# A change to a kernel

A Trainium2 kernel in Tile. Each change is traced through the code before it is run; then its result is given, and at the end why.

## The kernel

This version passes the check below.

~~~python
from contextlib import ExitStack
import concourse.bass as bass
import concourse.tile as tile
from concourse import mybir
from concourse.bass import ts
from concourse.masks import make_identity
from concourse._compat import with_exitstack
F32 = mybir.dt.float32
AF = mybir.ActivationFunctionType
ALU = mybir.AluOpType
AX = mybir.AxisListType
P = 128
N_HEADS = 16
TOP_K = 2
LN_EPS = 1e-5
DIV_EPS = 1e-8
@with_exitstack
def layer_kernel(
    ctx: ExitStack,
    tc: tile.TileContext,
    x: bass.AP,
    wqT: bass.AP,
    wkT: bass.AP,
    wvT: bass.AP,
    woT: bass.AP,
    bq: bass.AP,
    bk: bass.AP,
    bv: bass.AP,
    w_router: bass.AP,
    ebias: bass.AP,
    w_gate: bass.AP,
    w_up: bass.AP,
    w_down: bass.AP,
    a_gate: bass.AP,
    b_gate: bass.AP,
    a_up: bass.AP,
    b_up: bass.AP,
    a_down: bass.AP,
    b_down: bass.AP,
    out: bass.AP,
):
    nc = tc.nc
    PSUM = bass.MemoryType.PSUM
    DRAM = bass.MemoryType.DRAM
    EN = mybir.EngineType
    ctx.enter_context(tc.manual_schedule(engines={EN.PE, EN.DVE, EN.Activation, EN.Pool}))
    NT, D = x.shape
    DFF = w_gate.shape[1]
    E = w_router.shape[1]
    LR = a_gate.shape[1]
    RANK = LR // (E + 1)
    ER = E * RANK
    SCALE = 1.0 / RANK
    DK = D // N_HEADS
    HPC = P // DK
    NC = D // P
    NTILE = NT // P
    TB = 512
    TPB = TB // P
    NBATCH = 2
    TPBATCH = NTILE // NBATCH
    BT = NT // NBATCH
    FULL = DFF // P
    NP = FULL // 2
    REST = DFF - FULL * P
    RC = slice(FULL * P, DFF)
    SG = P // 32
    HD = D // 2
    UT = TB // 2
    NQ = UT // P
    NPQ = NC // 2
    def by_chunk(w):
        return w.rearrange("(c p) n -> p c n", p=P)
    def pool(stack, name, bufs=1, **k):
        return stack.enter_context(tc.tile_pool(name=name, bufs=bufs, reuse_waits="tile", **k))
    const = pool(ctx, "const")
    dram = ctx.enter_context(tc.tile_pool(name="dram", bufs=1, space=DRAM))
    slots = pool(ctx, "slots")
    def slot(k, shape, name):
        return slots.tile([P, *shape], F32, tag=f"s{k}", name=name)
    h_dram = [[dram.tile([2, P, 4, UT], F32, name=f"h_dram{b}_{j}") for j in range(NP)] for b in range(NBATCH)]
    r_dram = [dram.tile([2, REST, 2, UT], F32, name=f"r_dram{b}") for b in range(NBATCH)]
    q_dram = [[dram.tile([2, P, 4, UT], F32, name=f"q_dram{b}_{j}") for j in range(NPQ)] for b in range(NBATCH)]
    kvo_dram = [dram.tile([P, NC, D], F32, name=f"kvo_dram{b}") for b in range(NBATCH)]
    ffn_stack = ExitStack()
    ffn = pool(ffn_stack, "ffn")
    xnT = [[slot(2 * b + i, [2, BT], f"xnT{b}_{i}") for i in range(2)] for b in range(NBATCH)]
    def xt(b, c, cols):
        return xnT[b][c // 2][:, c % 2, cols]
    p2_stack = ExitStack()
    p2 = pool(p2_stack, "p2")
    p2w = pool(p2_stack, "p2w", bufs=2)
    p1_stack = ExitStack()
    p1 = pool(p1_stack, "p1", side="right")
    p1w = pool(p1_stack, "p1w", bufs=2, side="right")
    ident = const.tile([P, P], F32, name="ident")
    make_identity(nc, ident)
    x_sb = {}
    x_ring = slot(9, [4, D], "x_ring")
    def load_x(i):
        x_sb[i] = x_ring[:, i % 4, :]
        nc.sync.dma_start(out=x_sb[i], in_=x[ts(i, P), :])
    wk_sb = p1.tile([P, NC, D + E], F32, name="wk_sb")
    load_x(0)
    load_x(1)
    nc.scalar.dma_start(out=wk_sb[:, :, D:], in_=by_chunk(w_router))
    bk_sb = p1.tile([P, D], F32, name="bk_sb")
    nc.scalar.dma_start(out=bk_sb, in_=bk.partition_broadcast(P))
    for c in range(NC):
        nc.sync.dma_start(out=wk_sb[:, c, 0:D], in_=wkT[ts(c, P), :])
    load_x(2)
    load_x(3)
    a_in = p1.tile([P, NC, 2, LR], F32, name="a_in")
    for i, a in enumerate((a_gate, a_up)):
        nc.sync.dma_start(out=a_in[:, :, i, :], in_=by_chunk(a))
    ad_sb = const.tile([P, FULL + 1, LR], F32, name="ad_sb")
    nc.sync.dma_start(out=ad_sb[:, 0:FULL, :], in_=by_chunk(a_down[0 : FULL * P, :]))
    nc.sync.dma_start(out=ad_sb[0:REST, FULL, :], in_=a_down[RC, :])
    eb_sb = p2.tile([P, E], F32, name="eb_sb")
    nc.sync.dma_start(out=eb_sb, in_=ebias.partition_broadcast(P))
    bv_sb = p1.tile([P, NC], F32, name="bv_sb")
    with nc.allow_non_contiguous_dma("one column for each chunk"):
        nc.sync.dma_start(out=bv_sb, in_=bv.rearrange("(c p) -> p c", p=P))
    bq_sb = p2.tile([P, NC], F32, name="bq_sb")
    nc.sync.dma_start(out=bq_sb, in_=bq)
    n_sa = 2 * NC + FULL + 1
    n_sat = (n_sa + SG - 1) // SG
    sat = const.tile([P, n_sat, P], F32, name="sat")
    sa = p2.tile([P, n_sat * SG, 32], F32, name="sa")
    ones = p1.tile([P, P], F32, name="ones")
    nc.gpsimd.memset(ones, 1.0)
    ksd = []
    for b in range(NBATCH):
        t = p2.tile([P, 2, NC, 32], F32, name=f"ksd{b}")
        nc.gpsimd.memset(t, 0.0)
        ksd.append(t)
    nc.gpsimd.memset(sa, 0.0)
    agu_sb = p2.tile([P, NC, 2 * ER], F32, name="agu_sb")
    def gather_factors():
        for i in range(2):
            nc.gpsimd.tensor_copy(sa[:, i * NC : (i + 1) * NC, 0:RANK], a_in[:, :, i, ER:LR])
            nc.gpsimd.tensor_copy(agu_sb[:, :, i * ER : (i + 1) * ER], a_in[:, :, i, 0:ER])
        nc.gpsimd.tensor_copy(sa[:, 2 * NC : 2 * NC + FULL, 0:RANK], ad_sb[:, 0:FULL, ER:LR])
        nc.gpsimd.tensor_copy(sa[0:REST, 2 * NC + FULL, 0:RANK], ad_sb[0:REST, FULL, ER:LR])
    before = p2.tile([P, E, E], F32, name="before")
    nc.gpsimd.memset(before, 0.0)
    for e in range(1, E):
        nc.gpsimd.memset(before[:, e, 0:e], 1.0)
    spread = p2.tile([P, 2, P], F32, name="spread")
    def make_spread():
        for c in range(SG):
            rows = slice(c * 32, (c + 1) * 32)
            for g in range(2):
                nc.gpsimd.tensor_copy(
                    spread[rows, g, :].rearrange("p (h k) -> p h k", k=DK),
                    ident[rows, :]
                    .rearrange("p (c h j) -> p c h j", h=HPC, j=32 // HPC)[:, c, :, 4 * g : 4 * g + 1]
                    .to_broadcast([32, HPC, DK]),
                )
    mv = p1.tile([P, NTILE, nc.vector.BN_AGGR_DIM], F32, name="mv")
    rstd = p1.tile([P, NTILE], F32, name="rstd")
    wT = [const.tile([P, BT], F32, name=f"wT{b}") for b in range(NBATCH)]
    psum1 = ExitStack()
    ps_kv_pool = pool(psum1, "ps_kv", space=PSUM)
    ps_pool = [pool(psum1, "ps1", bufs=4, space=PSUM)]
    def bank(name, shape=None):
        return ps_pool[0].tile(shape or [P, TB], F32, tag="ps", name=name)
    def stats(first, n):
        for i in range(first, first + n):
            st = p1w.tile([P, nc.vector.BN_STATS_DIM], F32, tag="st", name=f"st{i}")
            nc.vector.bn_stats(out=st, in_=x_sb[i])
            nc.vector.bn_aggr(out=mv[:, i, :], in_=st)
        sl = slice(first, first + n)
        ve = p1w.tile([P, TPB], F32, tag="ve", name=f"ve{first}")[:, 0:n]
        nc.vector.tensor_scalar_add(ve, mv[:, sl, 1], LN_EPS)
        sd = p1w.tile([P, TPB], F32, tag="sd", name=f"sd{first}")[:, 0:n]
        nc.scalar.activation(sd, ve, AF.Sqrt)
        r0 = p1w.tile([P, TPB], F32, tag="r0", name=f"r0{first}")[:, 0:n]
        nc.vector.reciprocal(r0, sd)
        nt = p1w.tile([P, TPB], F32, tag="nt", name=f"nt{first}")[:, 0:n]
        nc.vector.tensor_mul(nt, r0, r0)
        nc.vector.tensor_mul(nt, nt, ve)
        nc.vector.tensor_scalar(nt, nt, -0.5, 1.5, ALU.mult, ALU.add)
        nc.vector.tensor_mul(rstd[:, sl], r0, nt)
    xns = {}
    def norm(i):
        xns[i] = p1w.tile([P, D], F32, tag="xn", name=f"xn{i}", bufs=4)
        nc.vector.tensor_scalar(
            xns[i], x_sb[i], mv[:, i, 0:1], rstd[:, i : i + 1], ALU.subtract, ALU.mult
        )
    def transpose_x(i):
        pt = bank(f"pt{i}", [P, NC, P])
        for c in range(NC):
            nc.tensor.transpose(pt[:, c, :], xns[i][:, ts(c, P)], ident)
        for k in range(2):
            nc.scalar.copy(xnT[i // TPBATCH][k][:, :, ts(i % TPBATCH, P)], pt[:, 2 * k : 2 * k + 2, :])
    lg = {}
    def project_k(i):
        cols = ts(i % TPBATCH, P)
        pk = [bank(f"pk{i}_{s}", [P, HD + s * E]) for s in range(2)]
        for c in range(NC):
            for s in range(2):
                nc.tensor.matmul(
                    pk[s], xt(i // TPBATCH, c, cols), wk_sb[:, c, s * HD : (s + 1) * HD + s * E],
                    start=(c == 0), stop=(c == NC - 1),
                )
        g, t = i // TPB, i % TPB
        if t == 0:
            lg[g] = p2.tile([P, TPB, E], F32, tag="lg", name=f"lg{g}", bufs=2)
        nc.scalar.copy(lg[g][:, t, :], pk[1][:, HD:])
        kt = p1w.tile([P, D], F32, tag="kt", name=f"kt{i}")
        for s in range(2):
            nc.vector.tensor_add(kt[:, ts(s, HD)], pk[s][:, 0:HD], bk_sb[:, ts(s, HD)])
        ek = p1w.tile([P, D], F32, tag="ek", name=f"ek{i}")
        nc.vector.tensor_scalar_min(ek, kt, 0.0)
        nc.scalar.activation(ek, ek, AF.Exp)
        return kt, ek
    def elu_k(kt, ek):
        nc.vector.scalar_tensor_tensor(kt, kt, 0.0, ek, ALU.max, ALU.add)
    def accumulate(i, pg, ksum, xn, kt):
        j = i % TPBATCH
        if j == 0:
            nc.gpsimd.tensor_copy(ksum, kt)
        else:
            nc.gpsimd.tensor_add(ksum, ksum, kt)
        for m in range(NC):
            nc.tensor.matmul(pg[m], xn[:, ts(m, P)], kt, start=(j == 0), stop=(j == TPBATCH - 1))
    class Finish:
        def __init__(self, b, pg, ksum):
            self.b, self.pg, self.ksum = b, pg, ksum
        def copies(self):
            self.gt = slot(7, [NC, D], f"gt{self.b}")
            for m in range(NC):
                nc.scalar.copy(self.gt[:, m, :], self.pg[m])
        def sums(self):
            pr = bank(f"pr{self.b}")
            nc.tensor.matmul(pr, ones, self.ksum, start=True, stop=True)
            self.ksr = p1.tile([P, D], F32, tag="ksr", name=f"ksr{self.b}")
            nc.scalar.copy(self.ksr, pr)
            pc = bank(f"pc{self.b}", [P, NC])
            for c in range(NC):
                nc.tensor.matmul(pc[:, c : c + 1], self.ksum[:, ts(c, P)], ones[:, 0:1], start=True, stop=True)
            for h in range(HPC):
                rows = slice(h * DK, (h + 1) * DK)
                for g in range(2):
                    nc.vector.tensor_copy(
                        ksd[self.b][rows, g, :, 8 * h + 4 * g : 8 * h + 4 * g + 4],
                        pc[rows, :].unsqueeze(2).to_broadcast([DK, NC, 4]),
                    )
        def values(self):
            self.kvd = p1.tile([P, NC, P], F32, tag="kvd", name=f"kvd{self.b}")
            nc.gpsimd.memset(self.kvd, 0.0)
            pv = bank(f"pv{self.b}", [P, NC, P])
            for c in range(NC):
                for m in range(NC):
                    nc.tensor.matmul(
                        pv[:, c, :], wv_sb[:, m, ts(c, P)], self.gt[:, m, ts(c, P)], start=(m == 0), stop=(m == NC - 1)
                    )
            for c in range(NC):
                for h in range(HPC):
                    rows = slice(h * DK, (h + 1) * DK)
                    at = slice(c * P + h * DK, c * P + (h + 1) * DK)
                    nc.vector.scalar_tensor_tensor(
                        self.kvd[rows, c, rows], self.ksr[rows, at], bv_sb[rows, c : c + 1], pv[rows, c, rows],
                        ALU.mult, ALU.add,
                    )
        def outputs(self):
            for c in range(NC):
                po = bank(f"pko{self.b}_{c}")
                nc.tensor.matmul(po, self.kvd[:, c, :], wo_sb[:, c, :], start=True, stop=True)
                nc.scalar.copy(self.gt[:, c, :], po)
            nc.sync.dma_start(out=kvo_dram[self.b], in_=self.gt)
    def shared_factors(i):
        pa = bank(f"psa{i}")
        nc.tensor.matmul(
            pa[:, 0:P], sa[:, i * SG : (i + 1) * SG, :].rearrange("p s r -> p (s r)"), ident, start=True, stop=True
        )
        nc.scalar.mul(sat[:, i, :], pa[:, 0:P], SCALE)
    def route(n):
        sc = p2.tile([P, TPB, E], F32, tag="sc", name=f"sc{n}")
        nc.scalar.activation(sc, lg[n], AF.Sigmoid)
        bi = p2.tile([P, TPB, E], F32, tag="bi", name=f"bi{n}")
        nc.vector.tensor_add(bi, sc, eb_sb.unsqueeze(1).to_broadcast([P, TPB, E]))
        sh = [P, TPB, E, E]
        bj = bi.unsqueeze(2).to_broadcast(sh)
        be = bi.unsqueeze(3).to_broadcast(sh)
        gt = p2.tile(sh, F32, tag="gt", name=f"gt{n}")
        nc.vector.tensor_tensor(gt, bj, be, ALU.is_gt)
        eq = p2.tile(sh, F32, tag="eq", name=f"eq{n}")
        nc.vector.tensor_tensor(eq, bj, be, ALU.is_equal)
        nc.vector.tensor_mul(eq, eq, before.unsqueeze(1).to_broadcast(sh))
        nc.vector.tensor_add(gt, gt, eq)
        rank = p2.tile([P, TPB, E], F32, tag="rank", name=f"rank{n}")
        nc.vector.tensor_reduce(rank, gt, AX.X, ALU.add)
        ws = p2.tile([P, TPB, E], F32, tag="ws", name=f"ws{n}")
        nc.vector.scalar_tensor_tensor(ws, rank, TOP_K - 0.5, sc, ALU.is_lt, ALU.mult)
        sm = p2.tile([P, TPB], F32, tag="sm", name=f"sm{n}")
        nc.vector.tensor_reduce(sm, ws, AX.X, ALU.add)
        nc.vector.tensor_scalar_add(sm, sm, DIV_EPS)
        nc.vector.reciprocal(sm, sm)
        nc.vector.tensor_scalar_mul(sm, sm, SCALE)
        nc.vector.tensor_mul(ws, ws, sm.unsqueeze(2).to_broadcast([P, TPB, E]))
        wx = p2.tile([P, TPB, 2, ER], F32, tag="wx", name=f"wx{n}")
        for t in range(TPB):
            nc.gpsimd.tensor_copy(
                wx[:, t, :, :].rearrange("p i (e r) -> p i e r", r=RANK),
                ws[:, t, :].unsqueeze(1).unsqueeze(3).to_broadcast([P, 2, E, RANK]),
            )
        return wx
    def weights_across(n, wx):
        pw = bank(f"pw{n}")
        for t in range(TPB):
            nc.tensor.transpose(pw[:, ts(t, P)], wx[:, t, :, :].rearrange("p i r -> p (i r)"), ident)
        nc.scalar.copy(wT[n // 2][:, ts(n % 2, TB)], pw)
    tsum = []
    def token_sums(b):
        b11, b12 = xnT[b][0][:, :, 0:TB], xnT[b][0][:, :, TB:BT]
        b21, b22 = xnT[b][1][:, :, 0:TB], xnT[b][1][:, :, TB:BT]
        ts_ = {1: b11, 2: b21, 3: b22}
        tsum.append(ts_)
        t12 = slot(10 if b == 0 else 9, [2, 2, TB], f"t12_{b}")
        ts_[5], ts_[6] = t12[:, 0], t12[:, 1]
        nc.gpsimd.tensor_sub(ts_[5], b12, b11)
        yield
        nc.gpsimd.tensor_sub(ts_[6], b22, ts_[5])
        yield
        t34 = slot(11, [2, 2, TB], "t34_0") if b == 0 else tsp.tile([P, 2, 2, TB], F32, tag="t2", name="t34_1")
        ts_[7], ts_[4] = t34[:, 0], t34[:, 1]
        nc.gpsimd.tensor_sub(ts_[7], b22, b12)
        yield
        nc.gpsimd.tensor_sub(ts_[4], b21, ts_[6])
        yield
    wqs = []
    def query_weight_sums():
        t = slot(8, [4, 2, HD], "wq_sums")
        a = wq_sb.rearrange("p (k2 k) (m2 m) -> p k2 k m2 m", k=2, m=HD)
        a11, a12, a21, a22 = (a[:, k2, :, m2, :] for m2 in range(2) for k2 in range(2))
        nc.gpsimd.tensor_add(t[:, 0], a21, a22)
        nc.gpsimd.tensor_sub(t[:, 1], t[:, 0], a11)
        nc.gpsimd.tensor_sub(t[:, 2], a11, a21)
        nc.gpsimd.tensor_sub(t[:, 3], a12, t[:, 1])
        wqs.extend((None, a11, a12, t[:, 3], a22, t[:, 0], t[:, 1], t[:, 2]))
    stats(0, 1)
    norm(0)
    stats(1, 1)
    norm(1)
    load_x(4)
    load_x(5)
    transpose_x(0)
    stats(2, 2)
    sums0, sums1 = token_sums(0), token_sums(1)
    late = None
    fin = []
    wx = {}
    for i in range(NTILE):
        if i == 0:
            wv_sb = slot(4, [NC, D], "wv_sb")
            nc.sync.dma_start(out=wv_sb, in_=by_chunk(wvT))
        if i == 1:
            wo_sb = slot(5, [NC, D], "wo_sb")
            nc.sync.dma_start(out=wo_sb, in_=by_chunk(woT))
        if i == 2:
            wq_sb = slot(6, [NC, D], "wq_sb")
            nc.sync.dma_start(out=wq_sb, in_=by_chunk(wqT))
        if i + 1 < NTILE:
            transpose_x(i + 1)
        if i + 2 < NTILE:
            norm(i + 2)
        if i + 6 < NTILE:
            load_x(i + 6)
        kt, ek = project_k(i)
        if i % 2 == 1 and i + 3 < NTILE:
            stats(i + 3, 2)
        n = i // TPB - 1
        if i % TPB == 0 and n >= 0:
            wx[n] = route(n)
        elu_k(kt, ek)
        if i % TPB == 2 and n >= 0:
            weights_across(n, wx[n])
        if i % TPBATCH == 3 and fin:
            fin[0].outputs()
        if i == 1:
            gather_factors()
            make_spread()
        if 3 <= i < 3 + n_sat:
            shared_factors(i - 3)
        if i == 4:
            query_weight_sums()
        if late is not None:
            accumulate(*late)
            if i % TPBATCH == 0:
                fin.append(Finish(i // TPBATCH - 1, late[1], late[2]))
                fin[0].copies()
            if i % TPBATCH == 1 and fin:
                fin[0].sums()
                fin[0].values()
        if i % TPBATCH == 0:
            pg = [ps_kv_pool.tile([P, D], F32, tag=f"pg{m}", name=f"pg{i}_{m}") for m in range(NC)]
            ksum = p1.tile([P, D], F32, tag="ksum", name=f"ksum{i}")
        late = (i, pg, ksum, xns.pop(i), kt)
        if TPBATCH + 2 <= i < TPBATCH + 6:
            next(sums0)
    bgu_sb = ffn.tile([2 * ER, DFF], F32, name="bgu_sb")
    for i, w in enumerate((b_gate, b_up)):
        nc.sync.dma_start(out=bgu_sb[i * ER : (i + 1) * ER, :], in_=w[0:ER, :])
    xa = [ffn.tile([P, BT], F32, name=f"xa{b}") for b in range(NBATCH)]
    bdiff = ffn.tile([2 * ER, NP * P], F32, name="bdiff")
    qt = {}
    def query_unit(b, c, hooks):
        if b == 0:
            q = {(k, g): p2w.tile([P, TB], F32, tag=f"qt{k}{g}", name=f"qt{k}{g}", bufs=1)
                 for k in (c, c + NPQ) for g in range(2)}
        else:
            t = slot(4 + c, [4, TB], f"qt1_{c}")
            q = {(k, g): t[:, 2 * i + g, :] for i, k in enumerate((c, c + NPQ)) for g in range(2)}
        qt.update({(b, k, g): v for (k, g), v in q.items()})
        c11, c12, c21, c22 = (q[k, g] for k in (c, c + NPQ) for g in range(2))
        def product(p):
            pq = bank(f"pq{p}_{b}_{c}")
            for k in range(2):
                nc.tensor.matmul(
                    pq, wqs[p][:, k, ts(c, P)], tsum[b][p][:, k, :], start=(k == 0), stop=(k == 1)
                )
            return pq
        def elu(k, g):
            v = q[k, g]
            eq = p2w.tile([P, TB], F32, tag="tmp", name=f"eq{b}_{k}_{g}", bufs=3)
            nc.vector.tensor_scalar(eq, v, bq_sb[:, k : k + 1], 0.0, ALU.add, ALU.min)
            nc.scalar.activation(v, v, AF.Relu, bias=bq_sb[:, k : k + 1])
            nc.scalar.activation(eq, eq, AF.Exp)
            later(lambda: nc.gpsimd.tensor_add(v, v, eq))
        def hook(name):
            for f in hooks.get(name, ()):
                f()
        nc.scalar.copy(c21, product(1))
        nc.vector.tensor_add(c11, c21, product(2))
        elu(c, 0)
        hook("P2")
        nc.vector.tensor_add(c21, c21, product(6))
        flush()
        hook("P6")
        nc.vector.tensor_add(c12, c21, product(5))
        hook("P5")
        p7 = product(7)
        nc.vector.tensor_add(c22, c12, p7)
        nc.vector.tensor_add(c21, c21, p7)
        elu(c + NPQ, 1)
        hook("P7")
        nc.vector.tensor_add(c12, c12, product(3))
        flush()
        elu(c, 1)
        hook("P3")
        nc.vector.tensor_add(c21, c21, product(4))
        flush()
        elu(c + NPQ, 0)
        hook("P4")
        flush()
    pending = []
    def later(f):
        pending.append(f)
    def flush():
        while pending:
            pending.pop(0)()
    def low_rank_in(n):
        b, g = divmod(n, 2)
        cols = ts(g, TB)
        pa = bank(f"pxa{n}")
        for c in range(NC):
            nc.tensor.matmul(pa, agu_sb[:, c, :], xt(b, c, cols), start=(c == 0), stop=(c == NC - 1))
        nc.vector.tensor_mul(xa[b][:, cols], pa, wT[b][:, cols])
    dens = {}
    def denominators(b):
        pd = bank(f"pd{b}")
        for g in range(2):
            for c in range(NC):
                nc.tensor.matmul(
                    pd[c * 32 : (c + 1) * 32, :], ksd[b][:, g, c, :], qt[b, c, g], start=(g == 0), stop=(g == 1)
                )
        den = p2w.tile([P, TB], F32, tag="den", name=f"den{b}", bufs=1)
        nc.vector.tensor_scalar_add(den, pd, DIV_EPS)
        nc.vector.reciprocal(den, den)
        dens[b] = den
    def attend(b, g):
        pb = []
        for c in range(NC):
            rows = slice(c * 32, (c + 1) * 32)
            pb.append(bank(f"pb{b}_{g}_{c}"))
            nc.tensor.matmul(pb[c], spread[rows, g, :], dens[b][rows, :], start=True, stop=True)
        for c in range(NC):
            v = qt[b, c, g]
            nc.vector.tensor_mul(v, v, pb[c])
            j, i = c % NPQ, c // NPQ
            nc.sync.dma_start(
                out=q_dram[b][j][:, :, 2 * i + g, :].rearrange("s p n -> p s n"),
                in_=v.rearrange("p (s n) -> p s n", n=UT),
            )
    A11, A12, A21, A22, S1, S2, S3, S4 = range(8)
    A_OF = {1: A11, 2: A12, 3: S4, 4: A22, 5: S1, 6: S2, 7: S3}
    wsum = {}
    def load_weights(j):
        ws = []
        for i, w in enumerate((w_gate, w_up)):
            if j % 2 and i == 0:
                t = slot(8, [8, 2 * P], f"w{i}_{j}")
            elif j % 2:
                t = tsp.tile([P, 8, 2 * P], F32, tag="t3", name=f"w{i}_{j}")
            else:
                t = tsp.tile([P, 8, 2 * P], F32, tag=f"t{i}", name=f"w{i}_{j}")
            v = t.rearrange("p s (k m) -> p s k m", m=P)
            for half in range(2):
                f = (j + half * NP) * P
                nc.sync.dma_start(
                    out=v[:, 2 * half : 2 * half + 2, :, :].rearrange("p s k m -> p (s k) m"),
                    in_=by_chunk(w)[:, :, f : f + P],
                )
            ws.append(t)
        sb = ffn.tile([P, 2, 2, P], F32, tag="sb", name=f"sb{j}", bufs=2)
        for i, w in enumerate((b_gate, b_up)):
            for k in range(SG):
                nc.sync.dma_start(
                    out=sb[k * 32 : k * 32 + RANK, i, :, :],
                    in_=w[ER:LR, 0 : 2 * NP * P].rearrange("r (h n) -> r h n", h=2)[:, :, ts(j, P)],
                )
        wsum[j] = (ws, sb)
    def fold_pe(j, i):
        sb = wsum[j][1]
        pf = []
        for k in range(NC):
            rows = slice(k * 32, k * 32 + RANK)
            pf.append(bank(f"pf{i}_{j}_{k}"))
            nc.tensor.matmul(pf[k][:, 0 : 2 * P], sat[rows, i, :], sb[rows, i, :, :], start=True, stop=True)
        return pf
    def fold_dve(j, i, pf):
        t = wsum[j][0][i]
        v = t.rearrange("p s (k m) -> p s k m", m=P)
        for k in range(NC):
            at = v[:, k // 2 : k // 2 + 3 : 2, k % 2, :]
            nc.vector.tensor_add(at, at, pf[k][:, 0 : 2 * P].rearrange("p (h m) -> p h m", h=2))
        nc.vector.tensor_add(t[:, S1, :], t[:, A21, :], t[:, A22, :])
        nc.vector.tensor_sub(t[:, S3, :], t[:, A11, :], t[:, A21, :])
        nc.vector.tensor_sub(t[:, S2, :], t[:, S1, :], t[:, A11, :])
        nc.vector.tensor_sub(t[:, S4, :], t[:, A12, :], t[:, S2, :])
    wx[3] = route(3)
    def last_sums():
        accumulate(*late)
        fin.append(Finish(1, late[1], late[2]))
        fin[1].copies()
        psum1.close()
        ps_pool[0] = pool(ctx, "ps", bufs=8, space=PSUM)
    query_unit(0, 0, {
        "P2": [last_sums],
        "P5": [lambda: fin[1].sums(), lambda: next(sums1), lambda: next(sums1)],
        "P3": [lambda: weights_across(3, wx[3])],
    })
    query_unit(0, 1, {
        "P2": [lambda: fin[1].values()],
        "P7": [lambda: fin[1].outputs()],
    })
    p1_stack.close()
    tsp = pool(ctx, "tsp", side="right")
    load_weights(0)
    for _ in range(2):
        next(sums1)
    nc.gpsimd.tensor_sub(bdiff, bgu_sb[:, 0 : NP * P], bgu_sb[:, NP * P : 2 * NP * P])
    low_rank_in(0)
    denominators(0)
    low_rank_in(1)
    def fold(j, i):
        return lambda: fold_dve(j, i, fold_pe(j, i))
    query_unit(1, 0, {
        "P2": [lambda: attend(0, 0)],
        "P7": [lambda: attend(0, 1)],
    })
    query_unit(1, 1, {
        "P6": [fold(0, 0)],
        "P7": [fold(0, 1)],
    })
    load_weights(1)
    low_rank_in(2)
    denominators(1)
    low_rank_in(3)
    def u_tile(name):
        return up_.tile([P, TB], F32, tag="u", name=name)
    def gated(gate, up, m, tag, store):
        h = hp.tile([P, TB], F32, tag="h", name=f"h{tag}")
        nc.scalar.activation(h[0:m, :], gate[0:m, :], AF.Sigmoid)
        def rest():
            nc.vector.tensor_mul(h[0:m, :], h[0:m, :], gate[0:m, :])
            nc.vector.tensor_mul(h[0:m, :], h[0:m, :], up[0:m, :])
            store(h)
        later(rest)
    def unit(j, b, hooks):
        ws = wsum[j][0]
        tag = f"{j}_{b}"
        f1, f2 = ts(j, P), ts(j + NP, P)
        blk = [ts(0, TB), ts(1, TB)]
        ps = {}
        c = {}
        def low_rank(terms):
            for p, w, cols, g in terms:
                for m in range(2):
                    ps[m, p] = bank(f"p{p}{m}_{tag}")
                    rows = slice(m * ER, (m + 1) * ER)
                    nc.tensor.matmul(ps[m, p], w[rows, cols], xa[b][rows, blk[g]], start=True, stop=False)
        def products(p):
            for m in range(2):
                first = (m, p) not in ps
                if first:
                    ps[m, p] = bank(f"p{p}{m}_{tag}")
                for k in range(2):
                    nc.tensor.matmul(
                        ps[m, p], ws[m][:, A_OF[p], ts(k, P)], tsum[b][p][:, k, :],
                        start=first and k == 0, stop=(k == 1),
                    )
            return ps[0, p], ps[1, p]
        def gate(half, g):
            def store(h):
                nc.sync.dma_start(
                    out=h_dram[b][j][:, :, 2 * half + g, :].rearrange("s p n -> p s n"),
                    in_=h.rearrange("p (s n) -> p s n", n=UT),
                )
            gated(c[0, half, g], c[1, half, g], P, f"{half}{g}_{tag}", store)
        def hook(name):
            for f in hooks.get(name, ()):
                f()
        low_rank([(2, bgu_sb, f1, 0), (5, bgu_sb, f2, 1)])
        u = [u_tile(f"u{m}_{tag}") for m in range(2)]
        u4 = [u_tile(f"v{m}_{tag}") for m in range(2)]
        pp = products(1)
        for m in range(2):
            nc.scalar.copy(u[m], pp[m])
        hook("P1")
        pp = products(2)
        for m in range(2):
            c[m, 0, 0] = u_tile(f"c11{m}_{tag}")
            nc.vector.tensor_add(c[m, 0, 0], u[m], pp[m])
        flush()
        gate(0, 0)
        pp = products(6)
        for m in range(2):
            nc.vector.tensor_add(u[m], u[m], pp[m])
        hook("P6")
        pp = products(5)
        for m in range(2):
            nc.vector.tensor_add(u4[m], u[m], pp[m])
        flush()
        hook("P5")
        pp = products(7)
        for m in range(2):
            c[m, 1, 1] = u_tile(f"c22{m}_{tag}")
            nc.vector.tensor_add(c[m, 1, 1], u4[m], pp[m])
            nc.vector.tensor_add(u[m], u[m], pp[m])
        gate(1, 1)
        hook("P7")
        low_rank([(3, bdiff, f1, 1), (4, bgu_sb, f2, 0)])
        pp = products(3)
        for m in range(2):
            nc.vector.tensor_add(u4[m], u4[m], pp[m])
            c[m, 0, 1] = u4[m]
        flush()
        gate(0, 1)
        pp = products(4)
        for m in range(2):
            nc.vector.tensor_add(u[m], u[m], pp[m])
            c[m, 1, 0] = u[m]
        flush()
        gate(1, 0)
    def rest_weights():
        t = p3.tile([P, 2, NC, REST], F32, name="w_rest")
        sb = p3.tile([P, 2, REST], F32, name="sb_rest")
        for i, (w, bw) in enumerate(((w_gate, b_gate), (w_up, b_up))):
            nc.sync.dma_start(out=t[:, i, :, :], in_=by_chunk(w)[:, :, RC])
            for k in range(SG):
                nc.sync.dma_start(out=sb[k * 32 : k * 32 + RANK, i, :], in_=bw[ER:LR, RC])
        return t, sb
    def fold_rest(i):
        t, sb = w_rest
        pf = []
        for k in range(NC):
            rows = slice(k * 32, k * 32 + RANK)
            pf.append(bank(f"pfr{i}_{k}"))
            nc.tensor.matmul(pf[k][:, 0:REST], sat[rows, i, :], sb[rows, i, :], start=True, stop=True)
        for k in range(NC):
            nc.vector.tensor_add(t[:, i, k, :], t[:, i, k, :], pf[k][:, 0:REST])
    def rest(b):
        ws = w_rest[0]
        ps = {}
        for g in range(2):
            for m in range(2):
                ps[m, g] = bank(f"pr{m}_{b}_{g}")
                rows = slice(m * ER, (m + 1) * ER)
                nc.tensor.matmul(ps[m, g][0:REST, :], bgu_sb[rows, RC], xa[b][rows, ts(g, TB)], start=True, stop=False)
        for g in range(2):
            for m in range(2):
                for k in range(NC):
                    nc.tensor.matmul(
                        ps[m, g][0:REST, :], ws[:, m, k, :], xt(b, k, ts(g, TB)), start=False, stop=(k == NC - 1)
                    )
            flush()
            def store(h, g=g):
                nc.sync.dma_start(
                    out=r_dram[b][:, :, g, :].rearrange("s p n -> p s n"),
                    in_=h[0:REST, :].rearrange("p (s n) -> p s n", n=UT),
                )
            gated(ps[0, g], ps[1, g], REST, f"r{b}_{g}", store)
    B_OF = {1: 0, 2: 2, 3: 3, 4: 7, 5: 4, 6: 5, 7: 6}
    def block_diffs(t):
        nc.gpsimd.tensor_sub(t[:, 4, :], t[:, 1, :], t[:, 0, :])
        nc.gpsimd.tensor_sub(t[:, 5, :], t[:, 3, :], t[:, 4, :])
        nc.gpsimd.tensor_sub(t[:, 6, :], t[:, 3, :], t[:, 1, :])
        nc.gpsimd.tensor_sub(t[:, 7, :], t[:, 2, :], t[:, 5, :])
    wd = []
    def load_down(j, k):
        t = slot(k, [8, 2 * P], f"wd{j}")
        for half in range(2):
            nc.sync.dma_start(
                out=t[:, 2 * half : 2 * half + 2, :].rearrange("p s n -> p (s n)"),
                in_=w_down[ts(j + half * NP, P), :],
            )
        wd.append(t)
    def fold_down(j, half):
        f = j + half * NP
        v = wd[j][:, 2 * half : 2 * half + 2, :].rearrange("p s n -> p (s n)")
        i = 2 * NC + f
        rows = slice(i % SG * 32, i % SG * 32 + RANK)
        pf = bank(f"pfd{f}")
        nc.tensor.matmul(pf, sat[rows, i // SG, :], sb_d[rows, :], start=True, stop=True)
        nc.vector.tensor_add(v, v, pf)
        if half == 1:
            block_diffs(wd[j])
    def load_kvo(b):
        ws = []
        for j in range(NPQ):
            if j == 0:
                t = tsp.tile([P, 8, 2 * P], F32, tag="t3", name=f"kvo{b}_0")
            else:
                t = slot(0, [8, 2 * P], f"kvo{b}_1")
            for half in range(2):
                nc.sync.dma_start(
                    out=t[:, 2 * half : 2 * half + 2, :].rearrange("p s n -> p (s n)"),
                    in_=kvo_dram[b][:, j + half * NPQ, :],
                )
            ws.append(t)
        return ws
    def load_last():
        sb = tsp.tile([P, D], F32, name="sb_d")
        for k in range(SG):
            nc.sync.dma_start(out=sb[k * 32 : k * 32 + RANK, :], in_=b_down[ER:LR, :])
        wdr = tsp.tile([REST + 1, D], F32, name="wdr")
        nc.sync.dma_start(out=wdr[0:REST, :], in_=w_down[RC, :])
        nc.sync.dma_start(out=wdr[REST : REST + 1, :], in_=b_down[LR : LR + 1, :])
        bd = tsp.tile([2 * ER, D], F32, name="bd_sb")
        for i in range(2):
            nc.sync.dma_start(out=bd[i * ER : (i + 1) * ER, :], in_=b_down[0:ER, :])
        return sb, wdr, bd
    def fold_down_rest():
        i = 2 * NC + FULL
        rows = slice(i % SG * 32, i % SG * 32 + RANK)
        pf = bank("pfdr")
        nc.tensor.matmul(pf[0:REST, :], sat[rows, i // SG, 0:REST], sb_d[rows, :], start=True, stop=True)
        nc.vector.tensor_add(wdr[0:REST, :], wdr[0:REST, :], pf[0:REST, :])
    sb_d, wdr, bd_sb = load_last()
    attend(1, 0)
    attend(1, 1)
    p2_stack.close()
    ph3 = ExitStack()
    up_ = pool(ph3, "u", bufs=11)
    hp = pool(ph3, "hp", bufs=4)
    p3 = pool(ph3, "p3")
    RING = ("s1", "s10", "s11", "t0", "t1", "s2", "s3", "s9", "t2")
    NF = NP + NPQ
    feats = {}
    def load_feature(u, i):
        at = RING[(NF * u + i) % len(RING)]
        t = (slots if at[0] == "s" else tsp).tile([P, 8, UT], F32, tag=at, name=f"f{u}_{i}")
        b, s = divmod(u, 2)
        nc.sync.dma_start(out=t[:, 0:4, :], in_=h_dram[b][i][s] if i < NP else q_dram[b][i - NP][s])
        feats[u, i] = t
    def feature_sums(u, i):
        t = feats[u, i]
        nc.vector.tensor_add(t[:, 4, :], t[:, 1, :], t[:, 3, :])
        nc.vector.tensor_sub(t[:, 6, :], t[:, 0, :], t[:, 1, :])
        nc.vector.tensor_sub(t[:, 5, :], t[:, 4, :], t[:, 0, :])
        nc.vector.tensor_sub(t[:, 7, :], t[:, 2, :], t[:, 5, :])
    for j in range(NP):
        if 0 < j < NP - 1:
            load_weights(j + 1)
        if j < NP - 1:
            load_down(j, 4 + j)
        else:
            load_down(j, 8)
        if j == 2:
            w_rest = rest_weights()
        for b in range(NBATCH):
            hooks = {"P5": [lambda j=j, b=b: fold_down(j, b)]}
            if j + 1 < NP:
                hooks["P5"].append(fold(j + 1, b))
            elif b == 0:
                hooks["P6"] = [lambda: fold_rest(0)]
                hooks["P5"].append(lambda: fold_rest(1))
            else:
                hooks["P6"] = [fold_down_rest]
            unit(j, b, hooks)
            if j == NP - 1:
                if b == 1:
                    for i in range(3):
                        feature_sums(0, i)
                    for i in range(3, 5):
                        load_feature(0, i)
                rest(b)
                if b == 0:
                    kvo = load_kvo(0)
                    for t in kvo:
                        block_diffs(t)
                    for i in range(3):
                        load_feature(0, i)
    flush()
    for i in range(3, 5):
        feature_sums(0, i)
    ph3.close()
    ffn_stack.close()
    for i in range(5, NF):
        load_feature(0, i)
        feature_sums(0, i)
    p4w = pool(ctx, "p4w", bufs=2)
    H_OF = {1: 0, 2: 2, 3: 7, 4: 3, 5: 4, 6: 5, 7: 6}
    ORDER = (1, 6, 7, 2, 5, 3, 4)
    d1, d2 = slice(0, HD), slice(HD, D)
    def load_unit(u):
        b, s = divmod(u, 2)
        hr = p4w.tile([REST + 1, 3, UT], F32, tag="hr", name=f"hr{u}")
        nc.gpsimd.memset(hr[REST : REST + 1, :, :], 1.0)
        nc.sync.dma_start(out=hr[0:REST, 0:2, :], in_=r_dram[b][s])
        nc.gpsimd.tensor_sub(hr[:, 2, :], hr[:, 0, :], hr[:, 1, :])
        xr = []
        for g in range(2):
            t = p4w.tile([P, NQ, D], F32, tag=f"xr{g}", name=f"xr{u}_{g}")
            first = b * BT + g * TB + s * UT
            nc.sync.dma_start(out=t, in_=x[first : first + UT, :].rearrange("(q p) d -> p q d", p=P))
            xr.append((t, first))
        return hr, xr
    def emit_unit(u, loaded, last):
        hr, xr = loaded
        b, s = divmod(u, 2)
        ps = {p: bank(f"po{p}_{u}", [P, NQ, HD]) for p in ORDER}
        def term(p, q, lhsT, rhs, start=False, stop=False):
            nc.tensor.matmul(ps[p][:, q, :], lhsT, rhs, start=start, stop=stop, skip_group_check=True)
        def products(n, w):
            f = feats[u, n]
            for p in ORDER:
                for q in range(NQ):
                    term(p, q, f[:, H_OF[p], ts(q, P)], w[:, B_OF[p], :],
                         start=(n == 0 and q == 0), stop=(n == NF - 1 and p in (1, 6, 7)))
        for n in range(NP):
            products(n, wd[n])
            if n == 1 and not last:
                for i in range(2):
                    load_feature(u + 1, i)
                    feature_sums(u + 1, i)
        ph = bank(f"ph{u}", [P, 2, UT])
        for j in range(NP):
            for half in range(2):
                nc.tensor.matmul(
                    ph[half * ER : (half + 1) * ER, :, :], ad_sb[:, j + half * NP, 0:ER],
                    feats[u, j][:, 2 * half : 2 * half + 2, :],
                    start=(j == 0), stop=(j == NP - 1 and half == 1), skip_group_check=True,
                )
        nc.tensor.matmul(
            ph[0:ER, :, :], ad_sb[0:REST, FULL, 0:ER], hr[0:REST, 0:2, :], start=False, stop=True, skip_group_check=True
        )
        had = p4w.tile([P, 3, UT], F32, tag="had", name=f"had{u}")
        nc.vector.tensor_mul(had[:, 0:2, :], ph, wT[b].rearrange("p (g n) -> p g n", g=2)[:, :, ts(s, UT)])
        nc.vector.tensor_sub(had[:, 2, :], had[:, 0, :], had[:, 1, :])
        if not last:
            for i in range(2, NF):
                load_feature(u + 1, i)
        for i in range(NPQ):
            products(NP + i, kvo[i])
        if u == 1:
            kvo_next = load_kvo(1)
            for t in kvo_next:
                block_diffs(t)
            kvo[:] = kvo_next
        def tmp(name):
            return p4w.tile([P, NQ, HD], F32, tag=name, name=f"{name}_{u}")
        (x1, first1), (x2, first2) = xr
        a, u2, u3 = tmp("a"), tmp("u2"), tmp("u3")
        nc.scalar.copy(a, ps[1])
        nc.gpsimd.tensor_add(x1[:, :, d1], x1[:, :, d1], a)
        nc.vector.tensor_add(u2, a, ps[6])
        nc.gpsimd.tensor_add(x1[:, :, d2], x1[:, :, d2], u2)
        nc.vector.tensor_add(u3, u2, ps[7])
        nc.vector.tensor_add(x2[:, :, d2], x2[:, :, d2], u3)
        nc.vector.tensor_add(x2[:, :, d1], x2[:, :, d1], u3)
        for t, w, end in ((hr, wdr, False), (had, bd_sb, True)):
            for p, i, d in ((5, 1, d2), (2, 0, d1), (3, 2, d2), (4, 1, d1)):
                for q in range(NQ):
                    term(p, q, t[:, i, ts(q, P)], w[:, d], stop=end)
        for t, d, p in ((x2, d2, 5), (x1, d2, 5), (x1, d1, 2), (x1, d2, 3), (x2, d1, 4)):
            nc.vector.tensor_add(t[:, :, d], t[:, :, d], ps[p])
            if t is x1 and p == 5:
                continue
            first = first1 if t is x1 else first2
            nc.sync.dma_start(
                out=out[first : first + UT, d].rearrange("(q p) d -> p q d", p=P), in_=t[:, :, d]
            )
        if not last:
            for i in range(2, NF):
                feature_sums(u + 1, i)
    nxt = load_unit(0)
    for u in range(4):
        this = nxt
        if u < 3:
            nxt = load_unit(u + 1)
        emit_unit(u, this, last=(u == 3))
def _laid_out(inputs):
    import numpy as np
    a = {k: np.asarray(v) for k, v in inputs.items()}
    at = {k[len("L0_attn_"):]: v for k, v in a.items() if k.startswith("L0_attn_")}
    ff = {k[len("L0_ffn_"):]: v for k, v in a.items() if k.startswith("L0_ffn_")}
    d = at["x"].shape[-1]
    def side_by_side(A, sA):
        return np.concatenate([A.transpose(1, 0, 2).reshape(A.shape[1], -1), sA], axis=1)
    def stacked(B, *more):
        return np.concatenate([B.reshape(-1, B.shape[2]), *more], axis=0)
    return {
        "x": at["x"].reshape(-1, d),
        "wqT": at["wq"].T,
        "wkT": at["wk"].T,
        "wvT": at["wv"].T,
        "woT": at["wo"].T,
        "bq": at["bq"].reshape(-1, P).T,
        "bk": at["bk"],
        "bv": at["bv"],
        "w_router": ff["W_router"],
        "ebias": ff["expert_bias"],
        "w_gate": ff["W_gate"],
        "w_up": ff["W_up"],
        "w_down": ff["W_down"],
        "a_gate": side_by_side(ff["A_gate"], ff["sA_gate"]),
        "b_gate": stacked(ff["B_gate"], ff["sB_gate"]),
        "a_up": side_by_side(ff["A_up"], ff["sA_up"]),
        "b_up": stacked(ff["B_up"], ff["sB_up"]),
        "a_down": side_by_side(ff["A_down"], ff["sA_down"]),
        "b_down": stacked(ff["B_down"], ff["sB_down"], at["bo"].reshape(1, -1)),
    }
def kernel(**inputs):
    import numpy as np
    import concourse.bacc as bacc
    from concourse.bass_utils import run_bass_kernel_spmd
    shape = np.asarray(inputs["L0_attn_x"]).shape
    nc = bacc.Bacc("TRN2", target_bir_lowering=False, num_devices=1)
    arrays, args = {}, []
    for name, a in _laid_out(inputs).items():
        a = np.ascontiguousarray(a)
        arrays[f"in_{name}_dram"] = a
        args.append(nc.dram_tensor(f"in_{name}_dram", a.shape, mybir.dt.from_np(a.dtype), kind="ExternalInput").ap())
    args.append(nc.dram_tensor("out_0_dram", (shape[0] * shape[1], shape[2]), F32, kind="ExternalOutput").ap())
    with tile.TileContext(nc) as tc:
        layer_kernel(tc, *args)
    r = run_bass_kernel_spmd(nc, [arrays], core_ids=[0])
    return r.results[0]["out_0_dram"].reshape(shape)
~~~

## The check

Each version is built for the chip and then run in the instruction-level simulator with its race detector on. The run must end, and the outputs must be finite and agree with the reference within bounds. A version can fail by a data race, a semaphore race, a deadlock, NaN or inf, wrong values, a read of memory that it has not written, or a refusal by the build. The simulator fills memory that was never written with NaN and refuses most reads of bytes that still belong to an earlier tile. Tile gives a tile its slot at its first write; tiles of one tag take their slots in the order in which the code first writes them, while other ready work may be reordered; a deadlock over slots is found when the kernel is built.

## Change 1, to the kernel above

~~~diff
--- before.py
+++ after.py
@@ -165,11 +165,12 @@
     ps_pool = [pool(psum1, "ps1", bufs=4, space=PSUM)]
     def bank(name, shape=None):
         return ps_pool[0].tile(shape or [P, TB], F32, tag="ps", name=name)
-    def stats(first, n):
+    def moments(first, n):
         for i in range(first, first + n):
             st = p1w.tile([P, nc.vector.BN_STATS_DIM], F32, tag="st", name=f"st{i}")
             nc.vector.bn_stats(out=st, in_=x_sb[i])
             nc.vector.bn_aggr(out=mv[:, i, :], in_=st)
+    def deviations(first, n):
         sl = slice(first, first + n)
         ve = p1w.tile([P, TPB], F32, tag="ve", name=f"ve{first}")[:, 0:n]
         nc.vector.tensor_scalar_add(ve, mv[:, sl, 1], LN_EPS)
@@ -335,20 +336,24 @@
         t = slot(8, [4, 2, HD], "wq_sums")
         a = wq_sb.rearrange("p (k2 k) (m2 m) -> p k2 k m2 m", k=2, m=HD)
         a11, a12, a21, a22 = (a[:, k2, :, m2, :] for m2 in range(2) for k2 in range(2))
+        wqs.extend((None, a11, a12, t[:, 3], a22, t[:, 0], t[:, 1], t[:, 2]))
         nc.gpsimd.tensor_add(t[:, 0], a21, a22)
+        yield
         nc.gpsimd.tensor_sub(t[:, 1], t[:, 0], a11)
+        yield
         nc.gpsimd.tensor_sub(t[:, 2], a11, a21)
+        yield
         nc.gpsimd.tensor_sub(t[:, 3], a12, t[:, 1])
-        wqs.extend((None, a11, a12, t[:, 3], a22, t[:, 0], t[:, 1], t[:, 2]))
-    stats(0, 1)
-    norm(0)
-    stats(1, 1)
-    norm(1)
-    load_x(4)
-    load_x(5)
+        yield
+    for i in range(2):
+        moments(i, 1)
+        deviations(i, 1)
+        norm(i)
+        load_x(i + 4)
     transpose_x(0)
-    stats(2, 2)
-    sums0, sums1 = token_sums(0), token_sums(1)
+    moments(2, 2)
+    deviations(2, 2)
+    wq_sums, sums0, sums1 = query_weight_sums(), token_sums(0), token_sums(1)
     late = None
     fin = []
     wx = {}
@@ -362,19 +367,24 @@
         if i == 2:
             wq_sb = slot(6, [NC, D], "wq_sb")
             nc.sync.dma_start(out=wq_sb, in_=by_chunk(wqT))
-        if i + 1 < NTILE:
+        if 0 < i < NTILE - 1:
             transpose_x(i + 1)
         if i + 2 < NTILE:
             norm(i + 2)
         if i + 6 < NTILE:
             load_x(i + 6)
         kt, ek = project_k(i)
-        if i % 2 == 1 and i + 3 < NTILE:
-            stats(i + 3, 2)
+        if i == 0:
+            transpose_x(1)
+        more = i % 2 == 1 and i + 3 < NTILE
+        if more:
+            moments(i + 3, 2)
+        elu_k(kt, ek)
+        if more:
+            deviations(i + 3, 2)
         n = i // TPB - 1
         if i % TPB == 0 and n >= 0:
             wx[n] = route(n)
-        elu_k(kt, ek)
         if i % TPB == 2 and n >= 0:
             weights_across(n, wx[n])
         if i % TPBATCH == 3 and fin:
@@ -384,8 +394,6 @@
             make_spread()
         if 3 <= i < 3 + n_sat:
             shared_factors(i - 3)
-        if i == 4:
-            query_weight_sums()
         if late is not None:
             accumulate(*late)
             if i % TPBATCH == 0:
@@ -398,6 +406,8 @@
             pg = [ps_kv_pool.tile([P, D], F32, tag=f"pg{m}", name=f"pg{i}_{m}") for m in range(NC)]
             ksum = p1.tile([P, D], F32, tag="ksum", name=f"ksum{i}")
         late = (i, pg, ksum, xns.pop(i), kt)
+        if 3 <= i < 7:
+            next(wq_sums)
         if TPBATCH + 2 <= i < TPBATCH + 6:
             next(sums0)
     bgu_sb = ffn.tile([2 * ER, DFF], F32, name="bgu_sb")
@@ -428,7 +438,8 @@
             nc.vector.tensor_scalar(eq, v, bq_sb[:, k : k + 1], 0.0, ALU.add, ALU.min)
             nc.scalar.activation(v, v, AF.Relu, bias=bq_sb[:, k : k + 1])
             nc.scalar.activation(eq, eq, AF.Exp)
-            later(lambda: nc.gpsimd.tensor_add(v, v, eq))
+            eng = nc.vector if c == NPQ - 1 and (k, g) in ((c, 1), (c + NPQ, 0)) else nc.gpsimd
+            later(lambda: eng.tensor_add(v, v, eq))
         def hook(name):
             for f in hooks.get(name, ()):
                 f()
@@ -545,11 +556,12 @@
         accumulate(*late)
         fin.append(Finish(1, late[1], late[2]))
         fin[1].copies()
+    def eight_banks():
         psum1.close()
         ps_pool[0] = pool(ctx, "ps", bufs=8, space=PSUM)
     query_unit(0, 0, {
         "P2": [last_sums],
-        "P5": [lambda: fin[1].sums(), lambda: next(sums1), lambda: next(sums1)],
+        "P5": [eight_banks, lambda: fin[1].sums(), lambda: next(sums1), lambda: next(sums1)],
         "P3": [lambda: weights_across(3, wx[3])],
     })
     query_unit(0, 1, {
@@ -857,19 +869,23 @@
                 for i in range(2):
                     load_feature(u + 1, i)
                     feature_sums(u + 1, i)
-        ph = bank(f"ph{u}", [P, 2, UT])
-        for j in range(NP):
-            for half in range(2):
+        ph = bank(f"ph{u}", [P, 2, P])
+        chunks = [(feats[u, j][:, 2 * half : 2 * half + 2, :], ad_sb[:, j + half * NP, 0:ER])
+                  for j in range(NP) for half in range(2)]
+        chunks.append((hr[0:REST, 0:2, :], ad_sb[0:REST, FULL, 0:ER]))
+        for n, (f, a) in enumerate(chunks):
+            for q in range(NQ):
                 nc.tensor.matmul(
-                    ph[half * ER : (half + 1) * ER, :, :], ad_sb[:, j + half * NP, 0:ER],
-                    feats[u, j][:, 2 * half : 2 * half + 2, :],
-                    start=(j == 0), stop=(j == NP - 1 and half == 1), skip_group_check=True,
+                    ph[q * ER : (q + 1) * ER, :, :], a, f[:, :, ts(q, P)],
+                    start=(n == 0), stop=(n == len(chunks) - 1), skip_group_check=True,
                 )
-        nc.tensor.matmul(
-            ph[0:ER, :, :], ad_sb[0:REST, FULL, 0:ER], hr[0:REST, 0:2, :], start=False, stop=True, skip_group_check=True
-        )
-        had = p4w.tile([P, 3, UT], F32, tag="had", name=f"had{u}")
-        nc.vector.tensor_mul(had[:, 0:2, :], ph, wT[b].rearrange("p (g n) -> p g n", g=2)[:, :, ts(s, UT)])
+        had = p4w.tile([P, 3, P], F32, tag="had", name=f"had{u}")
+        for q in range(NQ):
+            rows = slice(q * ER, (q + 1) * ER)
+            nc.vector.tensor_mul(
+                had[rows, 0:2, :], ph[rows, :, :],
+                wT[b].rearrange("p (g n) -> p g n", g=2)[rows, :, s * UT + q * P : s * UT + (q + 1) * P],
+            )
         nc.vector.tensor_sub(had[:, 2, :], had[:, 0, :], had[:, 1, :])
         if not last:
             for i in range(2, NF):
@@ -892,10 +908,18 @@
         nc.vector.tensor_add(u3, u2, ps[7])
         nc.vector.tensor_add(x2[:, :, d2], x2[:, :, d2], u3)
         nc.vector.tensor_add(x2[:, :, d1], x2[:, :, d1], u3)
-        for t, w, end in ((hr, wdr, False), (had, bd_sb, True)):
-            for p, i, d in ((5, 1, d2), (2, 0, d1), (3, 2, d2), (4, 1, d1)):
-                for q in range(NQ):
-                    term(p, q, t[:, i, ts(q, P)], w[:, d], stop=end)
+        of = {5: (1, d2), 2: (0, d1), 3: (2, d2), 4: (1, d1)}
+        def low_rank(pairs):
+            for pq in pairs:
+                for q, p in enumerate(pq):
+                    i, d = of[p]
+                    rows = slice(q * ER, (q + 1) * ER)
+                    term(p, q, had[rows, i, :], bd_sb[rows, d])
+        low_rank(((5, 2), (3, 4)))
+        for p, (i, d) in of.items():
+            for q in range(NQ):
+                term(p, q, hr[:, i, ts(q, P)], wdr[:, d])
+        low_rank(((2, 5), (4, 3)))
         for t, d, p in ((x2, d2, 5), (x1, d2, 5), (x1, d1, 2), (x1, d2, 3), (x2, d1, 4)):
             nc.vector.tensor_add(t[:, :, d], t[:, :, d], ps[p])
             if t is x1 and p == 5:
~~~

### Trace

1. Hunks in diff order.
- `stats` becomes `moments` (tag `st`, `mv`) and `deviations` (tags `ve`, `sd`, `r0`, `nt`, `rstd`).
- `query_weight_sums` becomes a generator (slot tag `s8`); `wqs.extend` moves ahead of the writes.
- The prologue becomes a two-trip loop with `load_x(i + 4)` inside (`x_ring`).
- Main loop: `transpose_x(1)` moves behind `project_k(0)`; `elu_k` moves between the two statistics halves; four `next(wq_sums)` run at i = 3..6.
- `elu`: two of the last unit's four adds move from Pool to DVE.
- `last_sums` loses the PSUM pool switch; `eight_banks` does it at "P5".
- `ph` and `had` shrink to 128 columns, with rows now indexed by q instead of half.
- The low-rank down products become K = 64 row tiles, before and after the `hr` products; `stop=end` disappears.

2. Sizes. D = 512 (the query code uses NC = 4 and HD = 256), and the slices `0:TB` and `TB:BT` matched to one another give BT = 1024 and NTILE = 16. TPBATCH = 8, UT = 256, NQ = 2. `wx` is transposed as 2*ER columns into a full-height bank, so ER = 64.

3. Does the earlier `load_x(4)` overwrite x tile 0 too soon? Ring index 4 % 4 = 0. Trip 0 emits moments, deviations and `norm(0)`, the last reader, then the load. Trip 1 does the same for index 1. `moments(2, 2)` reads indices 2 and 3, loaded earlier. In the loop at i = 1, `norm(3)` precedes `load_x(7)`, and `moments(4, 2)` reads tiles 4 and 5, already issued. At i = 11, `moments(14, 2)` reads indices 2 and 3, loaded at i = 8 and 9. i = 13 fails `i + 3 < NTILE`. Tile orders each load behind the reader, so the ring holds.

4. Is every `rstd` written before `norm` reads it? `norm(2)` at i = 0 and `norm(3)` at i = 1 use `deviations(2, 2)`. `norm(4)` at i = 2 uses `deviations(4, 2)` from i = 1. `norm(15)` at i = 13 uses the i = 11 call. `elu_k` between the halves touches only `kt` and `ek`. Nothing is read early.

5. Transposes. i = 0 runs `project_k(0)` on columns 0:128, filled by `transpose_x(0)`, then tile 1. i = 1 transposes tile 2, and i = 14 transposes 15; i = 15 does none. `project_k(1)` comes after tile 1's copies. Banks go pt0, pk0_0, pk0_1, pt1, with four buffers; the next, pt2, needs pt0, whose copies were emitted already. For `kt` with two buffers, `kt2` needs `accumulate` of tile 0, emitted at i = 1. No in-order engine waits on something behind it here.

6. The generator: is `wq_sb` bound, and are all four sums produced before use? The body starts at the first `next`, at i = 3; `wq_sb` is assigned at i = 2. Each `next` does one operation and stops at a yield: t0, t1 (reads t0), t2, t3 (reads t1). Four calls at i = 3, 4, 5, 6 match four yields. `wqs` holds views only, and its first consumer is `query_unit(0, 0)`, after the loop. Slot `s8` has its next tile, `w0_1`, written only after `query_unit(1, 1)`. All bytes read by `product` are written under those views.

7. The DVE adds. Does the lambda capture the right engine? `eng` is local to each `elu` call, so each closure keeps its own. For c = 1, (1, 1) and (3, 0) go to DVE. `tensor_add(v, v, eq)` has two full-height SBUF inputs in the same starting quadrant, which is legal. Its wait is on the ACT Relu and Exp, emitted before the flush. Tag `tmp` has three buffers: the fourth `eq` of a unit needs the first one's add, flushed after product 6. No cycle forms on DVE.

8. Pool switch. Are any old banks used after `psum1.close()`? "P2" runs the last `accumulate` and the copies of `pg`. Products 6 and 5 take banks from the four-buffer pool, and `nc.vector.tensor_add(c12, c21, product(5))` is emitted before `hook("P5")`. `eight_banks` is first in that list, before `fin[1].sums()`. Product 7 uses the new pool. Every old tile has had its reader emitted, and the new tiles wait by tile on whatever they overlap.

9. `ph`. One chunk is `a` [128, 64] against `f[:, :, ts(q, P)]` [128, 2, 128], so the output [64, 2, 128] is 1 KiB, inside a bank. q = 0 writes partitions 0–63 and q = 1 writes 64–127. Both use `start` at n = 0: can the second clear the first? By the Trainium skill's PSUM page a clear covers the bank only over the quadrants written, so the two halves are independent. Ten full chunks and the `hr` remainder go to each q; previously rows were split by half and summed through the duplicated `bd_sb`. Column tiles of one bank on disjoint partitions may run together by that page.

10. Weights for `had`. `wT[b]` rows repeat the 64 router weights twice, because `wx` is broadcast over `i`. Token columns are g*512 + s*256 + q*128, matching the feature blocks. Operands all start at partition q*64, and only `ph` is in PSUM. All of `had[:, 0:2]` is written by the two multiplies before the subtraction.

11. Is every low-rank term added exactly once? First call: (5,q0), (2,q1), (3,q0), (4,q1). Second: (2,q0), (5,q1), (4,q0), (3,q1). That is all eight, with rows of q on both `had` and `bd_sb`; `bd_sb` holds the same 64 rows twice, so row half 64–127 is right. Lhs [64, 128] and rhs [64, 256] fit `ps[p][:, q, :]`.

12. Row tiles 0 and 64 may run at the same time, and the skill's PSUM page says two row tiles writing one bank collide. Sequence of banks: 5/row 0, 2/row 64, 3/row 0, 4/row 64, then `hr`, then 2/row 0, 5/row 64, 4/row 0, 3/row 64. Neighbours on opposite row tiles always have different banks, and within one call no bank appears twice. Between the calls stand eight `hr` matmuls, two per bank; each bank's own return is separated by several others, and the TensorE page says MATMULs start and complete in program order. Whether `hr` itself is a full row tile depends on REST, which is not printed. Had it been a low tile, the last first-call matmul is on bank 4 while `hr` opens on 5, then 2, 3, with bank 4 six matmuls later. On the other side, `hr` ends on bank 4, then 2/row 0, then 5/row 64. No adjacent collision appears.

13. No `stop=True` reaches ps[2..5] now. Does the read then fail or give wrong data? The PSUM page says `last_mm` has no observable effect, and that a synchronised read in mid-group is allowed. These calls carry `skip_group_check=True`. Accumulation bits were cleared by `start` at n = 0, q = 0 and set by later writes, so the low-rank terms add. How the builder treats an unclosed group is not printed. The next unit's `start` clears anew.

14. Weighing. No fault was found. The riskiest new access is the pair of row tiles in `ps`, closed by `low_rank(((5, 2), (3, 4)))` and its mirror, which alternate banks; second is the missing `stop`, covered by `skip_group_check=True`. The forecast is a pass.

Verdict before the run: it passes the check (chance of passing: 85 in 100).

### Result

The version failed with a data race.

~~~text
PsumBankConflict: PSUM bank conflict (core 0): PE WRITE(po2_0_2949) and the earlier PE WRITE(po2_0_2949) both use PSUM bank 2, partitions 0-31, and nothing orders them: the earlier instruction is PE instruction #1012 and engine PE is only synchronized with PE instructions through #982. PSUM collision: two Tensor Engine matmuls from different row tiles (stationary operands at SBUF partitions 64 and 0, tiling mode 64x128) write the same PSUM bank quadrant (partitions 0-127 and 0-127) without ordering. The PE array runs different row tiles of one tiling mode concurrently; on trn2 this is NRT error 1004 (PSUM_COLLISION) at 4 or more fp32 columns per matmul and silently wrong sums at 1-2 columns.
Prior Instruction I-3111 :  PE Matmult wait:S[DVE_49]>=699 out=[dt.float32@po2_0_2949_set+256:[[512, 128], [1, 256]]] in=[dt.float32@bd_sb_1536_set+32768:[[512, 64], [1, 256]], dt.float32@had0_3058_set+24576:[[384, 64], [1, 128]]] start_tensor_calc=False stop_tensor_calc=False tile_size=(64, 128) tile_position=(64, 0) 
Current Instruction I-3122 :  PE Matmult out=[dt.float32@po2_0_2949_set:[[512, 128], [1, 256]]] in=[dt.float32@bd_sb_1536_set:[[512, 64], [1, 256]], dt.float32@had0_3058_set:[[384, 64], [1, 128]]] start_tensor_calc=False stop_tensor_calc=False tile_size=(64, 128) tile_position=(0, 0) 
~~~

## Trying a fix

The message names two writes of `po2_0`, unit 0. The prior one, PE #1012 (I-3111), is `low_rank(((5, 2), (3, 4)))` at p = 2, q = 1: offset 256, `had` and `bd_sb` rows from 64. The current one, I-3122, is `low_rank(((2, 5), (4, 3)))` at q = 0: offset 0, rows from 0. Between them come two low-rank and eight `hr` matmuls, but no wait that covers the earlier write; PE is synchronized only through #982. The change's `rows = slice(q * ER, (q + 1) * ER)` gives the halves of each bank different row tiles; banks 5, 3 and 4 repeat this. Distance in the queue does not order them. Each bank must see one 64-row tile. Pairing products 2 with 5 and 3 with 4 by q supplies that and keeps the packed low-rank work; padding `had` would give up its row tiles.

~~~diff
--- before.py
+++ after.py
@@ -855,7 +855,13 @@
         hr, xr = loaded
         b, s = divmod(u, 2)
-        ps = {p: bank(f"po{p}_{u}", [P, NQ, HD]) for p in ORDER}
+        ps = {p: bank(f"po{p}_{u}", [P, NQ, HD]) for p in (1, 6, 7)}
+        acc = {(p, q): ps[p][:, q, :] for p in ps for q in range(NQ)}
+        for pair in ((2, 5), (3, 4)):
+            for q in range(NQ):
+                both = bank(f"po{pair[0]}{pair[1]}{q}_{u}", [P, 2, HD])
+                for i, p in enumerate(pair):
+                    acc[p, q] = both[:, i, :]
         def term(p, q, lhsT, rhs, start=False, stop=False):
-            nc.tensor.matmul(ps[p][:, q, :], lhsT, rhs, start=start, stop=stop, skip_group_check=True)
+            nc.tensor.matmul(acc[p, q], lhsT, rhs, start=start, stop=stop, skip_group_check=True)
         def products(n, w):
             f = feats[u, n]
@@ -863,5 +869,6 @@
                 for q in range(NQ):
                     term(p, q, f[:, H_OF[p], ts(q, P)], w[:, B_OF[p], :],
-                         start=(n == 0 and q == 0), stop=(n == NF - 1 and p in (1, 6, 7)))
+                         start=(n == 0 and (p in (2, 3) or (p in ps and q == 0))),
+                         stop=(n == NF - 1 and p in ps))
         for n in range(NP):
             products(n, wd[n])
@@ -922,5 +929,6 @@
         low_rank(((2, 5), (4, 3)))
         for t, d, p in ((x2, d2, 5), (x1, d2, 5), (x1, d1, 2), (x1, d2, 3), (x2, d1, 4)):
-            nc.vector.tensor_add(t[:, :, d], t[:, :, d], ps[p])
+            for q in range(NQ):
+                nc.vector.tensor_add(t[:, q, d], t[:, q, d], acc[p, q])
             if t is x1 and p == 5:
                 continue
~~~

Each paired bank now gets 64-row matmuls from one q, hence one row tile. Three plus four accumulator banks and `ph` still make eight. In `ORDER`, products 2 and 3 touch their paired banks first, so they alone carry `start` there, once for each q; 5 and 4 find clear bits. Final adds split by q because a product now spans two banks. The remaining risks are a slip in the start flags and the absent `stop`, which the first run may not have reached. Chance of passing: 90 in 100.

The patched version passed the check.

The pass confirms that giving each shared bank one row tile removes the reported conflict, in all four units, and that the new start flags and the absent `stop` are accepted; the patched version was not run on a chip. It cures the fault and keeps the packed low-rank work. It gives up the separate release of products 2 and 5, and of 3 and 4. "Each bank must see one 64-row tile" is too strong: a real wait would also do.

## Why change 1 failed

The Trainium skill's PSUM page gives the deciding rule: different row tiles may not write one bank at the same time, and software has to order them. Different columns of the bank do not help. Before the change each `had` operand had full height and, like the `hr` operands, started at partition 0, so no matmul wrote these banks from row position 64.

Harm on a chip is unclear: the TensorE page says that matmuls start and complete in program order, and several others lie between the two writes, so a real overlap looks unlikely. That was not run.

The trace in hindsight. Step 12 visited the right place and listed the sequence correctly, yet closed it with "No adjacent collision appears". It took distance in the instruction stream, plus MATMULs that "start and complete in program order", for an ordering of row tiles, while the PSUM page that it relied on leaves that to software. Its test "within one call no bank appears twice" stops at the call, although the mirrored second call exists to revisit every bank from the other row tile. A list for each bank of the `rows` it gets would have shown both tiles for all four. Step 14 repeats the error when it treats the risk as closed because the calls "alternate banks".

Step 9's "Ten full chunks" is an inference, since `DFF` is not printed; nothing rests on it. Step 1's "the last unit's four adds" is too narrow: the test `c == NPQ - 1` does not look at `b`, so the second query unit of both batches changes; nothing rests on that either. Step 13's missing `stop` was no fault in this check: the patched version passed without one on the banks of products 2 to 5.

To carry over. When a change splits a contraction into K-row tiles, list for each PSUM bank every row tile that writes it until the bank is read. More than one row tile of one tiling mode in the same quadrant of a bank needs a real ordering, and intervening matmuls were not counted as one here.
